# A change to a kernel

A Trainium2 kernel in raw Bass for eight cores. Each change is traced through the code before it is run; then its result is given, and at the end why.

## The inputs

From the reference program:

~~~python
kernel_name = 'mk_prb_d1_jaxref_1024_d9d627'
~~~

The reference program's inputs, by name, type and shape, before any split over the cores:

~~~text
L0_attn_x: float32 [16, 2048, 1024]
L0_attn_Wqkv: float32 [1024, 3072]
L0_attn_bqkv: float32 [3072]
L0_attn_Wproj: float32 [1024, 1024]
L0_attn_bproj: float32 [1024]
L0_attn_mapping: int32 [4096]
L0_ffn_w_gate: float32 [2816, 1024]
L0_ffn_w_up: float32 [2816, 1024]
L0_ffn_w_down: float32 [1024, 2816]
~~~

## The kernel

This version passes the check below. Parts that the changes do not touch are left out, as marked.

~~~python
import numpy as np
import ml_dtypes
import concourse.bass as bass
import concourse.mybir as mybir
from concourse.bass_utils import run_bass_kernel_spmd
from concourse.bass_core_rust import IndirectOffsetOnAxis
from contextlib import ExitStack
F32 = mybir.dt.float32
BF16 = mybir.dt.bfloat16
FP16 = mybir.dt.float16
I32 = mybir.dt.int32
U16 = mybir.dt.uint16
# ... lines 13 to 16 left out
SEQ = 2048
D = 1024
NT = SEQ // 128
NSEQ = 2
NTT = NSEQ * NT
H = 16
HP = H // 2
I3 = 3072
FI = 2816
NKC = D // 128
NIC = FI // 128
SCALE = 0.125
NSEG = 8
# ... lines 30 to 36 left out
GRID = 1.5 * 2.0 ** 32
VW = H * 65
PVG = 18
# ... lines 40 to 46 stand in the diff
CHUNKS = []
for _r in range(NKC):
    for _c0, _cw in ((0, 1024), (1024, 1024), (2048, 768)):
        CHUNKS.append(("d", _r, _c0, _cw))
for _r in range(NIC):
    CHUNKS.append(("g", _r, 0, 1024))
# ... lines 53 to 68 stand in the diff
    order += [("v", 0, kt, oc) for kt in range(4) for oc in range(2)]
    for j in range(NTT + 2):
        if j >= 2:
            order += [("p", j - 2, oc) for oc in range(2)]
        pair = j // 2 + 1
        if pair < NT:
            order += [("q", pair, 2 * (j % 2) + i) for i in range(2)]
# ... lines 76 to 85 stand in the diff
FILL = fill_order()
TURN = turn_order()
class Sem:
# ... lines 89 to 91 left out
    def inc(self, inst, n=1):
        inst.then_inc(self.h, n)
        self.v += n
        return self.v
def build_nc():
    nc = bass.Bass("TRN2", target_bir_lowering=False)
    xin = nc.dram_tensor("xin", [NSEQ * SEQ, D], F32, kind="ExternalInput").ap()
    Wqkv = nc.dram_tensor("Wqkv", [D, I3], F32, kind="ExternalInput").ap()
    Wproj = nc.dram_tensor("Wproj", [D, D], F32, kind="ExternalInput").ap()
    bvp = nc.dram_tensor("bvp", [2, D], F32, kind="ExternalInput").ap()
# ... lines 102 to 104 left out
    mrow = nc.dram_tensor("mrow", [2, D], I32, kind="ExternalInput").ap()
    wg = nc.dram_tensor("wg", [FI, D], F32, kind="ExternalInput").ap()
    wu = nc.dram_tensor("wu", [FI, D], F32, kind="ExternalInput").ap()
    wd = nc.dram_tensor("wd", [D, FI], F32, kind="ExternalInput").ap()
# ... lines 109 to 112 left out
    out = nc.dram_tensor("out", [NSEQ * SEQ, D], F32, kind="ExternalOutput").ap()
    partial_dram = nc.dram_tensor("partial_dram", [NSEQ * SEQ, D], F32, kind="Internal").ap()
    wdq_dram = nc.dram_tensor("wdq_dram", [D, FI], BF16, kind="Internal").ap()
    kd = [nc.dram_tensor(f"kd{s}", [(NSEG + 1) * 128, 512], BF16, kind="Internal").ap() for s in range(NSEQ)]
    vd = [nc.dram_tensor(f"vd{s}", [(NSEG + 1) * 64, VW], BF16, kind="Internal").ap() for s in range(NSEQ)]
# ... lines 118 to 120 left out
    O_D = O_W1 + 45056
    O_Q = O_D + 45056
    O_P = O_Q + 16384
    O_R = O_P + 16384
    O_END = 229344
    class Region:
        def __init__(self, start, end):
            self.at, self.end = start, end
        def place(self, name, shape, dt):
            n = 1
            for d in shape[1:]:
                n *= d
            n *= {F32: 4, I32: 4, BF16: 2, FP16: 2, U16: 2, I16: 2}[dt]
            o = self.at
            self.at += (n + 31) // 32 * 32
            assert self.at <= self.end, (name, self.at, self.end)
            return nc.alloc_sbuf_tensor_at(name, shape, dt, offset=o)
    r0 = Region(O_W0, O_W1)
    wgT = [r0.place("wgT0", [128, NKC, HU], BF16)]
    wuT = [r0.place("wuT0", [128, NKC, HU], BF16)]
    r1 = Region(O_W1, O_D)
    wgT.append(r1.place("wgT1", [128, NKC, HU], BF16))
# ... lines 143 to 149 stand in the diff
    iota = rz.place("iota", [128, 2], F32)
    mix = rz.place("mix", [128, 20], I32)
    sgi = rz.place("sgi", [1, 32], I32)
    sgb = rz.place("sgb", [1, 32], BF16)
    rk = Region(O_W1, O_D)
    Wk_sb = rk.place("Wk_sb", [128, NKC, D], BF16)
    Wv_sb = rk.place("Wv_sb", [128, NKC, D], BF16)
    xnTk = [None, rk.place("xnTk1", [128, NKC, 512], BF16)]
    vst = [rk.place(f"vst{i}", [128, HP, 65], BF16) for i in range(3)]
    ra = Region(O_D, O_Q)
    QT = [ra.place(f"QT{i}", [128, NKC, 256], BF16) for i in range(2)]
    Kb = [ra.place(f"Kb{i}", [128, 2, 512], BF16) for i in range(2)]
    Vb = [ra.place(f"Vb{i}", [128, VW], BF16) for i in range(3)]
    ssub = ra.place("ssub", [128, 1024], F32)
# ... lines 164 to 176 stand in the diff
    xn = [rr.place(f"xn{i}", [128, D], BF16) for i in range(2)]
    wrow = [rr.place(f"wrow{i}", [128, D], F32) for i in range(3)]
    wki = rr.place("wki", [128, D], I16)
    wc = [rr.place(f"wc{i}", [128, D], U16) for i in range(2)]
    rows = rr.place("rows", [128, D], BF16)
# ... lines 182 to 184 left out
    xidx = rr.place("xidx", [128, 40], I32)
# ... lines 186 to 192 left out
    FREE = rr.at
# ... lines 194 to 200 left out
    rx = Region(O_R, O_R + 4096)
    xqT = [rx.place(f"xqT{i}", [128, NKC, 128], BF16) for i in range(2)]
    rx = Region(O_R + 8192, O_R + 20480)
    xb = [rx.place(f"xb{i}", [128, D], F32) for i in range(2)]
    xc = [rx.place(f"xc{i}", [128, D], U16) for i in range(2)]
    rq, rp = Region(O_Q, O_P), Region(O_P, O_R)
    sg = [rq.place("sg0", [128, HU], F32), rp.place("sg1", [128, HU], F32)]
    su = [rq.place("su0", [128, HU], F32), rp.place("su1", [128, HU], F32)]
    xki = rq.place("xki", [128, D], I16)
    hki = rp.place("hki", [128, HU], I16)
    rh = Region(O_R + 4096, O_R + 8192)
# ... lines 212 to 214 left out
    rb = Region(O_R + 20480, O_END)
    pp = [rb.place(f"pp{i}", [128, D], F32) for i in range(2)]
    hc = [rb.place(f"hc{i}", [128, HU], U16) for i in range(2)]
    hqT = [rb.place(f"hqT{i}", [128, HB, 128], BF16) for i in range(3)]
    assert rb.at <= FREE
    with ExitStack() as st:
        psb = lambda n, s, d: st.enter_context(nc.psum_tensor(n, s, d))
        mksem = lambda n: Sem(st.enter_context(nc.semaphore(n)))
# ... lines 223 to 225 left out
        acc = [psb(f"acc{i}", [128, 512], F32) for i in range(2)]
        psG = [psS[:, 0:512], psS[:, 512:1024], psT[:].bitcast(F32)]
        psV = [psPV[:, 512 * i:512 * (i + 1)] for i in range(3)]
        psD = [acc[0][:], acc[1][:]]
        blocks = lambda ap: ap.rearrange("p (g s) -> p g s", s=16)
        spread = lambda ap, nb: ap.rearrange("p g -> p g ()").broadcast_to((128, nb, 16))
        h64 = lambda ap: ap.rearrange("p (g d) -> p g d", d=64)
        ld_ix, ld_sg, ld_c, ld_mr = mksem("ld_ix"), mksem("ld_sg"), mksem("ld_c"), mksem("ld_mr")
        ld_row, ld_wk, ld_wv, ld_wq, ld_wp = [mksem("ld_" + n) for n in ("row", "wk", "wv", "wq", "wp")]
# ... lines 235 to 246 stand in the diff
        v_ld = [mksem(f"v_ld{i}") for i in range(3)]
        s_pe, s_max, s_sub, s_exp = [mksem("s_" + n) for n in ("pe", "max", "sub", "exp")]
        pv_pe, pv_eps, pv_rcp, pv_ev = [mksem("pv_" + n) for n in ("pe", "eps", "rcp", "ev")]
        w_ld = [mksem(f"w_ld{i}") for i in range(3)]
        w_am, w_sc, w_rc, w_v, w_k, w_vh, w_rnd, w_out = [
            mksem("w_" + n) for n in ("am", "sc", "rc", "v", "k", "vh", "rnd", "out")]
        w_tr = [mksem(f"w_tr{i}") for i in range(2)]
        wd_tr = mksem("wd_tr")
        xld = [mksem(f"xld{i}") for i in range(2)]
        pld = [mksem(f"pld{i}") for i in range(2)]
        padd = [mksem(f"padd{i}") for i in range(2)]
        ost = [mksem(f"ost{i}") for i in range(2)]
        xqt = [mksem(f"xqt{i}") for i in range(2)]
        hqt = [mksem(f"hqt{i}") for i in range(3)]
        gate_done, up_done, down_u = mksem("gate_done"), mksem("up_done"), mksem("down_u")
        silu_ev, copy_ev, h_k, h_vh = mksem("silu_ev"), mksem("copy_ev"), mksem("h_k"), mksem("h_vh")
        x_bn, x_ag, x_e, x_p, x_rs, x_n = [mksem("x_" + n) for n in ("bn", "ag", "e", "p", "rs", "n")]
        x_am, x_sc, x_rc, x_v, x_k, x_vh, x_rnd, x_out = [
            mksem("x_" + n) for n in ("am", "sc", "rc", "v", "k", "vh", "rnd", "out")]
        h_mul, h_am, h_sc, h_rc, h_v, h_rnd, h_out = [
            mksem("h_" + n) for n in ("mul", "am", "sc", "rc", "v", "rnd", "out")]
        resid = mksem("resid")
        NU = 2 * NTT
# ... lines 270 to 282 stand in the diff
                        if c >= 3:
                            sync.wait_ge(w_k.h, c - 2)
                        w_ld[c % 3].inc(sync.dma_start(
                            out=wrow[c % 3][:, 0:cw],
                            in_=src[128 * r:128 * (r + 1), c0:c0 + cw]), 16)
                    if c >= 2:
# ... lines 289 to 293 left out
                                out=wdq_dram[128 * r:128 * (r + 1), c0:c0 + cw],
                                in_=wc[b % 2][:, 0:cw].bitcast(BF16)), 16)
# ... lines 296 to 308 stand in the diff
                    if c in (NCH - 6, NCH - 4):
                        t = (c - (NCH - 6)) // 2
                        sync.wait_ge(ln_ap.h, len(NORM))
                        xld[t].inc(sync.dma_start(out=xb[t][:], in_=xin[128 * t:128 * (t + 1), :]), 16)
                for t in range(2):
                    sync.wait_ge(x_out.h, t + 1)
                    if t == 0:
                        sync.wait_ge(fill_pe.h, FILL[("q", NT - 2, 3)] + 1)
                    xqt[t].inc(sync.dma_start_transpose(out=xqT[t][:], in_=xc[t][:].bitcast(BF16)), 16)
                    sync.wait_ge(x_k.h, t + 1)
                    xld[t].inc(sync.dma_start(out=xb[t][:], in_=xin[128 * (t + 2):128 * (t + 3), :]), 16)
                sync.wait_ge(w_tr[0].h, moved(NWD - 2))
                sync.wait_ge(w_tr[1].h, moved(NWD - 1))
                sync.wait_ge(fill_ev.h, FILL[("p", NTT - 1, 1)] + 1)
# ... lines 323 to 332 left out
                for s in range(0, NU + 5):
                    if s % 2 == 1:
                        t = (s + 5) // 2
                        if 4 <= t < NTT:
                            sync.wait_ge(x_k.h, t - 1)
                            xld[t % 2].inc(sync.dma_start(out=xb[t % 2][:], in_=xin[128 * t:128 * (t + 1), :]), 16)
# ... lines 339 to 364 left out
            def _(pool):
                def gather_x(e):
# ... lines 367 to 391 stand in the diff
                def norm_scale(e):
                    n = NORM[e]
                    mv, o = lnst[n % 2], lnr[n % 2]
                    pool.wait_ge(ln_ag.h, n + 1)
                    if n >= 2:
                        pool.wait_ge(ln_ap.h, n - 1)
                    ln_e.inc(pool.tensor_scalar(o[:, 2:3], mv[:, 13:14], 1e-5, None, ALU.add))
                    pool.wait_ge(ln_e.h, n + 1)
                    ln_p.inc(pool.tensor_tensor(o[:, 0:1], o[:, 2:3], mhalf[:], ALU.pow))
                    pool.wait_ge(ln_p.h, n + 1)
                    ln_rs.inc(pool.tensor_scalar(o[:, 1:2], mv[:, 12:13], o[:, 0:1], -1.0, ALU.mult, ALU.mult))
                def x_scale(t):
# ... lines 404 to 407 left out
                    x_e.inc(pool.tensor_scalar(o[:, 2:3], mv[:, 13:14], 1e-5, None, ALU.add))
                    pool.wait_ge(x_e.h, t + 1)
# ... lines 410 to 470 stand in the diff
                        x_scale(1)
                for s in range(0, NU):
# ... lines 473 to 477 left out
                    if s % 2 == 1:
                        pool.wait_ge(pld[r % 2].h, 16 * (r // 2 + 1))
                        padd[r % 2].inc(pool.dma_start(out=pp[r % 2][:], in_=xin[128 * r:128 * (r + 1), :],
                                                       accum_op=ALU.add), 16)
            @blk.tensor
            def _(pe):
                def turn_x(e):
                    n, t = TURN[e], NORM[e]
                    pe.wait_ge(ln_ap.h, t + 1)
                    if n >= 1:
                        pe.wait_ge(turn_ev.h, n)
                    m = None
                    for c in range(NKC):
                        m = pe.transpose(psT[:, 128 * c:128 * (c + 1)], xn[t % 2][:, 128 * c:128 * (c + 1)], ident[:])
                    assert turn_pe.v == n
                    turn_pe.inc(m)
# ... lines 494 to 502 left out
                def bank(n):
                    if n >= 2:
                        pe.wait_ge(fill_ev.h, n - 1)
                    assert fill_pe.v == n, (fill_pe.v, n)
                    return acc[n % 2]
                def keys(seq, hp):
                    if seq == 0 and hp == 0:
                        pe.wait_ge(ld_wk.h, 16 * NKC)
                    if hp == 0:
                        pe.wait_ge(turn_ev.h, TURN[("k", 4 * seq + 3)] + 1)
                    a = bank(FILL[("kt", seq, hp)])
                    m = None
                    for k in range(NKC):
                        m = pe.matmul(a[:], Wk_sb[:, k, 128 * hp:128 * (hp + 1)], xnTk[seq][:, k, :],
                                      start=(k == 0), stop=(k == NKC - 1))
                    fill_pe.inc(m)
                def values(seq, kt, oc):
                    if seq == 0 and kt == 0 and oc == 0:
                        pe.wait_ge(ld_wv.h, 16 * NKC)
                        pe.wait_ge(ld_row.h, 16)
                        pe.wait_ge(mk_ok.h, 1)
                    a = bank(FILL[("v", seq, kt, oc)])
                    pe.matmul(a[:], sel[:, 256:384], rows[:, 512 * oc:512 * (oc + 1)], start=True, stop=False)
                    m = None
                    for k in range(NKC):
                        m = pe.matmul(a[:], xnTk[seq][:, k, 128 * kt:128 * (kt + 1)],
                                      Wv_sb[:, k, 512 * oc:512 * (oc + 1)], start=False, stop=(k == NKC - 1))
                    fill_pe.inc(m)
                def queries(pair, f):
                    if pair == 0 and f == 0:
                        pe.wait_ge(ld_wq.h, 16 * NKC)
# ... lines 534 to 543 left out
                def scores(j):
                    b, pair = j % 2, j // 2
                    pe.wait_ge(k_ld[b].h, 32 * (j // 2 + 1))
                    pe.wait_ge(fill_ev.h, FILL[("q", pair, 3)] + 1)
# ... lines 548 to 553 left out
                    mask = rows[:, 64 * (j % NT):64 * (j % NT) + 64].rearrange("p q -> p () q").broadcast_to((128, HP, 64))
                    for par in range(2):
                        pe.matmul(h64(psS[:, 512 * par:512 * (par + 1)]), sel[:, 0:128], mask, start=True, stop=False)
                    m = None
                    for hp in range(HP):
                        for half in range(2):
                            for par in range(2):
                                m = pe.matmul(
                                    psS[64 * half:64 * half + 64, 512 * par + 64 * hp:512 * par + 64 * hp + 64],
                                    Kb[b][64 * par:64 * par + 64, half, 64 * hp:64 * hp + 64],
                                    QT[pair % 2][64 * par:64 * par + 64, hp, 128 * b + 64 * half:128 * b + 64 * half + 64],
                                    start=False, stop=(hp == HP - 1))
                    s_pe.inc(m)
                def weigh(j):
# ... lines 568 to 581 left out
                    pv_pe.inc(m)
                def project(j, oc):
                    if j == 0 and oc == 0:
                        pe.wait_ge(ld_wp.h, 16 * NKC)
                    if oc == 0:
                        pe.wait_ge(turn_ev.h, TURN[("a", j)] + 1)
                    a = bank(FILL[("p", j, oc)])
                    pe.matmul(a[:], sel[:, 128:256], rows[:, 512 * oc:512 * (oc + 1)], start=True, stop=False)
                    m = None
                    for c in range(NKC):
                        m = pe.matmul(a[:], atT[j % 2][:, c, :], Wp_sb[:, c, 512 * oc:512 * (oc + 1)],
                                      start=False, stop=(c == NKC - 1))
                    fill_pe.inc(m)
                pe.wait_ge(ld_c.h, 80)
                pe.wait_ge(sg_ok.h, 1)
# ... lines 597 to 622 stand in the diff
                    pair = j // 2 + 1
                    if pair < NT:
                        queries(pair, 2 * (j % 2))
                        queries(pair, 2 * (j % 2) + 1)
                    for e in more_fills(j):
                        if e[0] == "kt":
                            keys(e[1], e[2])
                        else:
                            values(e[1], e[2], e[3])
                    if j >= 1:
                        turn_a(j - 1)
                for s in range(NU + 3):
                    if s < NU:
# ... lines 636 to 644 left out
                        for c, (i0, iw) in enumerate(UCH):
# ... lines 646 to 648 left out
                            elif g == 0:
                                pe.wait_ge(s_sub.h, NTT)
                            elif g == 2:
# ... lines 652 to 660 left out
                            elif g == 0:
# ... lines 662 to 671 left out
                    if u >= 0:
# ... lines 673 to 676 left out
                        if u == 0:
                            pe.wait_ge(wd_tr.h, 16 * NKC)
                            pe.wait_ge(fill_ev.h, len(FILL))
                        m = None
                        for oc in range(2):
                            for k in range(HB):
                                m = pe.matmul(psD[oc], hqT[u % 3][:, k, :],
                                              wdT[:, HB * half + k, 512 * oc:512 * (oc + 1)],
# ... lines 685 to 687 left out
            def _(act):
                def quant(c):
                    cw = CHUNKS[c][3]
                    act.wait_ge(w_v.h, c + 1)
                    w_k.inc(act.activation(wki[:, 0:cw], wrow[c % 3][:, 0:cw], AF.Copy, scale=QS14, bias=-0.5))
                    act.wait_ge(w_k.h, c + 1)
                    if c >= 2:
                        act.wait_ge(w_tr[c % 2].h, moved(c - 2))
                    w_vh.inc(act.activation(wc[c % 2][:, 0:cw].bitcast(FP16), wki[:, 0:cw], AF.Copy,
                                            scale=C_MUL, bias=C_ADD))
                def apply(e):
                    n = NORM[e]
                    act.wait_ge(ln_rs.h, n + 1)
                    if n >= 2:
                        act.wait_ge(turn_pe.h, TURN[NORMED[n - 2]] + 1)
                    ln_ap.inc(act.activation(xn[n % 2][:], raw_x(e)[:], AF.Identity,
                                             bias=lnr[n % 2][:, 1:2], scale=lnr[n % 2][:, 0:1]))
                def untwist_x(e):
                    n, t = TURN[e], e[1]
                    if e[0] == "k":
                        dst = xnTk[t // 4][:, :, 128 * (t % 4):128 * (t % 4 + 1)]
                    else:
                        dst = xnT[(t // 2) % 2][:, :, 128 * (t % 2):128 * (t % 2 + 1)]
                        if t >= 4:
                            act.wait_ge(fill_pe.h, FILL[("q", t // 2 - 2, 3)] + 1)
                    act.wait_ge(turn_pe.h, n + 1)
                    assert turn_ev.v == n
                    turn_ev.inc(act.copy(dst, psT[:].rearrange("p (c t) -> p c t", t=128)))
                def untwist_a(j):
                    n = TURN[("a", j)]
                    act.wait_ge(turn_pe.h, n + 1)
                    if j >= 2:
                        act.wait_ge(fill_pe.h, FILL[("p", j - 2, 1)] + 1)
                    assert turn_ev.v == n
                    turn_ev.inc(act.copy(atT[j % 2][:], psT[:].rearrange("p (c t) -> p c t", t=128)))
                def key_out(seq, hp):
# ... lines 724 to 749 stand in the diff
                    if f == 0 and pair >= 2:
                        act.wait_ge(s_pe.h, 2 * (pair - 1))
                    assert fill_ev.v == n
                    act.activation(QT[pair % 2][:, 2 * f, :], acc[n % 2][:, 0:256], AF.Identity,
                                   bias=bq_sb[:, 2 * f:2 * f + 1], scale=1.0)
                    fill_ev.inc(act.activation(QT[pair % 2][:, 2 * f + 1, :], acc[n % 2][:, 256:512], AF.Identity,
                                               bias=bq_sb[:, 2 * f + 1:2 * f + 2], scale=1.0))
                def exponent(j):
                    act.wait_ge(s_sub.h, j + 1)
                    if j >= 2:
                        act.wait_ge(pv_pe.h, j - 1)
                    s_exp.inc(act.activation(sexp[j % 2][:], ssub[:], AF.Exp, scale=SCALE))
                def project_out(j):
                    for oc in range(2):
                        n = FILL[("p", j, oc)]
                        act.wait_ge(fill_pe.h, n + 1)
                        if j >= 2 and oc == 0:
                            act.wait_ge(p_st[j % 2].h, 16 * (j // 2))
                        assert fill_ev.v == n
                        fill_ev.inc(act.copy(po[j % 2][:, 512 * oc:512 * (oc + 1)], acc[n % 2][:]))
                    act.wait_ge(fill_ev.h, FILL[("p", j, 1)] + 1)
# ... lines 771 to 787 left out
                ld_c.inc(act.dma_start(out=onesr[:], in_=ones_in[:, :]), 16)
                ld_c.inc(act.dma_start(out=iota[:], in_=iota_in[:, :]), 16)
# ... lines 790 to 860 stand in the diff
                        quant(now[0])
                    pair = j // 2 + 1
                    if pair < NT:
                        query_out(pair, 2 * (j % 2))
                        query_out(pair, 2 * (j % 2) + 1)
                    for e in more_fills(j):
                        if e[0] == "kt":
                            key_out(e[1], e[2])
# ... lines 869 to 881 left out
                for s in range(0, NU + 2):
# ... lines 883 to 891 left out
                    if hq_now:
# ... lines 893 to 895 left out
                        elif u == 0:
# ... lines 897 to 901 left out
                    if s < NU:
                        for c, (i0, iw) in enumerate(UCH):
# ... lines 904 to 917 left out
            def _(dve):
# ... lines 919 to 956 left out
                def norm_stats(e):
                    n = NORM[e]
# ... lines 959 to 966 stand in the diff
                    ln_bn.inc(dve.bn_stats(st_[:, 6:12], x[:, 512:1024]))
                def norm_aggr(e):
                    n = NORM[e]
                    dve.wait_ge(ln_bn.h, 2 * (n + 1))
                    ln_ag.inc(dve.bn_aggr(lnst[n % 2][:, 12:14], lnst[n % 2][:, 0:12]))
                def score_max(j):
                    dve.wait_ge(s_pe.h, j + 1)
                    s_max.inc(dve.tensor_reduce(smax[:], h64(psS[:]), AX.X, ALU.max))
                def score_sub(j):
# ... lines 976 to 978 left out
                    s_sub.inc(dve.tensor_tensor(h64(ssub[:]), h64(psS[:]),
# ... lines 980 to 983 left out
                def weight_sum(j):
                    dve.wait_ge(pv_pe.h, j + 1)
# ... lines 986 to 1028 left out
                ix_ok.inc(dve.tensor_scalar(xidx[:, 0:20], mix[:], 2047.0, 0.0, ALU.min, ALU.add))
                ix_ok.inc(dve.tensor_scalar(xidx[:, 20:40], mix[:], 2047.0, 2048.0, ALU.min, ALU.add))
# ... lines 1031 to 1034 left out
                dve.wait_ge(sg_int.h, 1)
                sg_ok.inc(dve.tensor_scalar_min(sgb[:], sgi[:], float(NSEG)))
                dve.memset(kzero[:], 0.0)
# ... lines 1038 to 1044 stand in the diff
                dve.wait_ge(mk_f.h, 1)
                dve.wait_ge(zero_ok.h, 1)
                mk_ok.inc(dve.tensor_scalar(rows[0:2, :], mrf[:], 1.0, -8e9, ALU.min, ALU.mult))
                dve.wait_ge(sg_ps.h, 1)
                dve.wait_ge(ld_c.h, 80)
                kv_ix.inc(dve.tensor_scalar(kgi[:], psS[:, 0:32], 128.0, iota[:, 0:1], ALU.mult, ALU.add))
                sgp = psS[:, 0:32].rearrange("p (j h) -> p j h", h=2)
# ... lines 1052 to 1059 stand in the diff
                    for n in behind.get(c, []):
                        norm_stats(NORMED[n])
                        norm_aggr(NORMED[n])
                left = False
                for j in range(NTT + 1):
# ... lines 1065 to 1080 left out
                        weight_recip(j - 1)
                    if now:
# ... lines 1083 to 1094 stand in the diff
                        w_rescale(now[0])
                        w_recip(now[1])
                        w_divide(now[1])
                    if j < NTT and now and now[-1] == NCH - 1:
                        left = True
                    elif left:
# ... lines 1101 to 1118 left out
                for s in range(0, NU + 4):
                    r = (s - 5) // 2
                    if s % 2 == 1 and 0 <= r < NTT:
                        dve.wait_ge(down_u.h, 2 * (r + 1))
                        dve.wait_ge(padd[r % 2].h, 16 * (r // 2 + 1))
                        for oc in range(2):
                            resid.inc(dve.tensor_add(pp[r % 2][:, 512 * oc:512 * (oc + 1)], psD[oc],
                                                     pp[r % 2][:, 512 * oc:512 * (oc + 1)]))
# ... lines 1127 to 1176 left out
def kernel(L0_attn_x, L0_attn_Wqkv, L0_attn_bqkv, L0_attn_Wproj, L0_attn_bproj,
# ... lines 1178 to 1183 left out
    consts = dict(
        Wqkv=np.ascontiguousarray(np.asarray(L0_attn_Wqkv, np.float32)),
        bvp=np.ascontiguousarray(np.stack([bproj, bqkv[2 * D:3 * D]])),
        bqk=np.ascontiguousarray(bqkv[0:2 * D].reshape(2 * NKC, 128).T),
        Wproj=np.ascontiguousarray(np.asarray(L0_attn_Wproj, np.float32)),
# ... lines 1189 to 1208 left out
~~~

## The check

Each version is built for the chip and then run in the instruction-level simulator with its race detector on. The run must end, and the outputs must be finite and agree with the reference within bounds. A version can fail by a data race, a semaphore race, a deadlock, NaN or inf, wrong values, a read of memory that it has not written, or a refusal by the build. The simulator fills memory that was never written with NaN and refuses most reads of bytes that still belong to an earlier tile.

## Change 1, to the kernel above

~~~diff
--- before.py
+++ after.py
@@ -40,7 +40,8 @@
 NKT = 8
 def norm_order():
     order = [("k", i) for i in range(4)] + [("q", j) for j in range(4)]
-    order += [("k", i) for i in range(4, NKT)] + [("q", j) for j in range(4, NTT)]
+    order += [("q", 4), ("k", 4), ("k", 5), ("q", 5), ("k", 6), ("k", 7)]
+    order += [("q", j) for j in range(6, NTT)]
     return {e: n for n, e in enumerate(order)}
 NORM = norm_order()
 NORMED = list(NORM)
@@ -53,16 +54,23 @@
     CHUNKS.append(("u", _r, 0, 1024))
 NCH = len(CHUNKS)
 NWD = 3 * NKC
-NPRO = 13
+NPRO = 11
 CHUNK_END = [min(NCH, NPRO + ((j + 1) * (NCH - NPRO) + 30) // (NTT - 1)) for j in range(NTT)]
 def slot_chunks(j):
     return list(range(CHUNK_END[j - 1] if j else NPRO, CHUNK_END[j]))
+MORE = [("kt", 1, hp) for hp in range(HP)] + [("v", 1, kt, oc) for kt in range(4) for oc in range(2)]
 def more_fills(j):
-    if j < 4:
-        return [("kt", 1, 2 * j), ("kt", 1, 2 * j + 1)]
+    if j < 2:
+        return []
     if j < 8:
-        return [("v", 1, j - 4, 0), ("v", 1, j - 4, 1)]
-    return []
+        return MORE[2 * (j - 2):2 * (j - 2) + 2]
+    return MORE[j + 4:j + 5]
+def turned_in(j):
+    first = {0: [("q", 4), ("k", 4), ("k", 5)], 1: [("q", 5), ("k", 6), ("k", 7)]}
+    return first.get(j, [("q", j + 4)] if j + 4 < NTT else [])
+def normed_in(j):
+    first = {0: [("k", 6), ("k", 7)], 1: [("q", 6), ("q", 7)]}
+    return first.get(j, [("q", j + 6)] if j + 6 < NTT else [])
 def fill_order():
     order = [("kt", 0, hp) for hp in range(HP)]
     order += [("q", 0, f) for f in range(4)]
@@ -76,10 +84,9 @@
         order += more_fills(j)
     return {e: n for n, e in enumerate(order)}
 def turn_order():
-    order = NORMED[0:NKT + 4]
+    order = NORMED[0:8]
     for j in range(NTT + 1):
-        if j + 4 < NTT:
-            order.append(("q", j + 4))
+        order += turned_in(j)
         if j >= 1:
             order.append(("a", j - 1))
     return {e: n for n, e in enumerate(order)}
@@ -143,7 +150,7 @@
     wuT.append(r1.place("wuT1", [128, NKC, HU], BF16))
     wdT = Region(O_D, O_Q).place("wdT", [128, NIC, D], BF16)
     rz = Region(O_W0, O_W1)
-    xgk = [rz.place(f"xgk{i}", [128, D], F32) for i in range(NKT)]
+    xgk = [rz.place(f"xgk{i}", [128, D], F32) for i in range(8)]
     ktst = rz.place("ktst", [128, NSEG, HP, 64], BF16)
     kzero = rz.place("kzero", [128, 512], BF16)
     onesr = rz.place("onesr", [1, 128], BF16)
@@ -164,13 +171,14 @@
     sexp = [ra.place(f"sexp{i}", [128, 1024], BF16) for i in range(2)]
     atk = [ra.place(f"atk{i}", [128, PVG * 64], BF16) for i in range(2)]
     atT = [ra.place(f"atT{i}", [128, NKC, 128], BF16) for i in range(2)]
+    xnTk[0] = Region(ra.at, ra.at + 8192).place("xnTk0", [128, NKC, 512], BF16)
     po = [ra.place(f"po{i}", [128, D], F32) for i in range(2)]
+    vst.append(ra.place("vst3", [128, HP, 65], BF16))
     rkx = Region(O_D, O_Q)
     mri = rkx.place("mri", [2, D], I32)
     mrf = rkx.place("mrf", [2, D], F32)
     Wq_sb = Region(O_Q, O_P).place("Wq_sb", [128, NKC, D], BF16)
     Wp_sb = Region(O_P, O_R).place("Wp_sb", [128, NKC, D], BF16)
-    xnTk[0] = Region(O_P, O_R).place("xnTk0", [128, NKC, 512], BF16)
     rr = Region(O_R, O_END)
     xnT = [rr.place(f"xnT{i}", [128, NKC, 256], BF16) for i in range(2)]
     xg = [rr.place(f"xg{i}", [128, D], F32) for i in range(2)]
@@ -235,12 +243,13 @@
         ix_ok, sg_int, sg_ok, sg_ps, kv_ix = [mksem(n) for n in ("ix_ok", "sg_int", "sg_ok", "sg_ps", "kv_ix")]
         zero_ok, mk_f, mk_ok, vst_ok = [mksem(n) for n in ("zero_ok", "mk_f", "mk_ok", "vst_ok")]
         xk_ld = [mksem(f"xk_ld{i}") for i in range(NKT)]
+        xq_ld = [mksem(f"xq_ld{i}") for i in range(4)]
         xg_ld = [mksem(f"xg_ld{i}") for i in range(2)]
         ln_bn, ln_ag, ln_e, ln_p, ln_rs, ln_ap = [mksem("ln_" + n) for n in ("bn", "ag", "e", "p", "rs", "ap")]
         turn_pe, turn_ev = mksem("turn_pe"), mksem("turn_ev")
         fill_pe, fill_ev = mksem("fill_pe"), mksem("fill_ev")
-        kt_st = mksem("kt_st")
-        v_st = [mksem(f"v_st{i}") for i in range(3)]
+        kt_st = [mksem(f"kt_st{i}") for i in range(2)]
+        v_st = [mksem(f"v_st{i}") for i in range(4)]
         z_st = mksem("z_st")
         p_st = [mksem(f"p_st{i}") for i in range(2)]
         k_ld = [mksem(f"k_ld{i}") for i in range(2)]
@@ -270,13 +279,23 @@
         UCH = [(0, 512), (512, 512), (1024, 384)]
         moved = lambda c: 16 * (c // 2 + 1)
         def raw_x(e):
-            return xgk[e[1]] if e[0] == "k" else xg[e[1] % 2]
+            if e[0] == "k":
+                return xgk[e[1] % 4]
+            return xgk[4 + e[1]] if e[1] < 4 else xg[e[1] % 2]
         def value_store(seq, kt, oc):
             return 8 * seq + 2 * kt + oc
+        v_stored = lambda seq: 16 * 2 * (seq + 1)
         with nc.Block() as blk:
             @blk.sync
             def _(sync):
                 for c in range(NCH + 2):
+                    if c == 3:
+                        sync.wait_ge(vst_ok.h, 1)
+                        for seq in range(NSEQ):
+                            z_st.inc(sync.dma_start(out=kd[seq][NSEG * 128:, :], in_=kzero[:]), 16)
+                            for oc in range(2):
+                                z_st.inc(sync.dma_start(out=vd[seq][NSEG * 64:, 520 * oc:520 * (oc + 1)],
+                                                        in_=vst[0][0:64, :, :].rearrange("p h e -> p (h e)")), 16)
                     if c < NCH:
                         kind, r, c0, cw = CHUNKS[c]
                         src = {"d": wd, "g": wg, "u": wu}[kind]
@@ -296,13 +315,14 @@
                         else:
                             dst = (wgT if kind == "g" else wuT)[r // HB]
                             if b == NWD:
-                                sync.wait_ge(ln_ap.h, NKT + 4)
-                                sync.wait_ge(kt_st.h, 32)
+                                sync.wait_ge(ln_ap.h, NORM[("k", NKT - 1)] + 1)
+                                sync.wait_ge(kt_st[0].h, 32)
+                                sync.wait_ge(kt_st[1].h, 32)
                                 sync.wait_ge(z_st.h, 96)
                             if b == NWD + 2 * HB:
                                 sync.wait_ge(fill_pe.h, FILL[("v", 1, 3, 1)] + 1)
-                                for i in range(3):
-                                    sync.wait_ge(v_st[i].h, 16 * len(range(i, 16, 3)))
+                                for i in range(4):
+                                    sync.wait_ge(v_st[i].h, v_stored(1))
                             w_tr[b % 2].inc(sync.dma_start_transpose(
                                 out=dst[:, :, 128 * (r % HB):128 * (r % HB + 1)],
                                 in_=wc[b % 2][:].bitcast(BF16)), 16)
@@ -367,25 +387,30 @@
                     if e[0] == "k":
                         t = e[1]
                         col = 20 * (t // 4) + 16 + t % 4
+                        if t >= 4:
+                            pool.wait_ge(ln_ap.h, NORM[("k", t - 4)] + 1)
                         xk_ld[t].inc(pool.indirect_dma_start(
-                            xgk[t][:], None, xin[:, :], IndirectOffsetOnAxis(xidx[:, col:col + 1], 0)), 16)
+                            xgk[t % 4][:], None, xin[:, :], IndirectOffsetOnAxis(xidx[:, col:col + 1], 0)), 16)
                     else:
                         q = e[1]
                         col = 20 * (q // NT) + q % NT
-                        if q >= 2:
+                        if q >= 6:
                             pool.wait_ge(ln_ap.h, NORM[("q", q - 2)] + 1)
-                        xg_ld[q % 2].inc(pool.indirect_dma_start(
-                            xg[q % 2][:], None, xin[:, :], IndirectOffsetOnAxis(xidx[:, col:col + 1], 0)), 16)
-                def gather_kv(j):
+                        ld = xq_ld[q] if q < 4 else xg_ld[q % 2]
+                        ld.inc(pool.indirect_dma_start(
+                            raw_x(e)[:], None, xin[:, :], IndirectOffsetOnAxis(xidx[:, col:col + 1], 0)), 16)
+                def gather_k(j):
                     seq, jj = j // NT, j % NT
                     if j >= 2:
                         pool.wait_ge(s_pe.h, j - 1)
-                    if j >= 3:
-                        pool.wait_ge(pv_pe.h, j - 2)
                     for half in range(2):
                         k_ld[j % 2].inc(pool.indirect_dma_start(
                             Kb[j % 2][:, half, :], None, kd[seq][:, :],
                             IndirectOffsetOnAxis(kgi[:, 2 * jj + half:2 * jj + half + 1], 0)), 16)
+                def gather_v(j):
+                    seq, jj = j // NT, j % NT
+                    if j >= 3:
+                        pool.wait_ge(pv_pe.h, j - 2)
                     v_ld[j % 3].inc(pool.indirect_dma_start(
                         Vb[j % 3][:], None, vd[seq][:, :],
                         IndirectOffsetOnAxis(vgi[:, jj:jj + 1], 0)), 16)
@@ -410,61 +435,76 @@
                     x_p.inc(pool.tensor_tensor(o[:, 0:1], o[:, 2:3], mhalf[:], ALU.pow))
                     pool.wait_ge(x_p.h, t + 1)
                     x_rs.inc(pool.tensor_scalar(o[:, 1:2], mv[:, 12:13], o[:, 0:1], -1.0, ALU.mult, ALU.mult))
-                for c in range(NKC):
+                for c in range(4):
                     ld_wk.inc(pool.dma_start(out=Wk_sb[:, c, :], in_=Wqkv[128 * c:128 * (c + 1), D:2 * D]), 16)
                 pool.wait_ge(ix_ok.h, 2)
                 for i in range(4):
                     gather_x(("k", i))
+                for c in range(4, NKC):
+                    ld_wk.inc(pool.dma_start(out=Wk_sb[:, c, :], in_=Wqkv[128 * c:128 * (c + 1), D:2 * D]), 16)
                 gather_x(("q", 0))
                 gather_x(("q", 1))
+                for c in range(4):
+                    ld_wq.inc(pool.dma_start(out=Wq_sb[:, c, :], in_=Wqkv[128 * c:128 * (c + 1), 0:D]), 16)
+                norm_scale(("k", 0))
+                norm_scale(("k", 1))
+                for c in range(4, NKC):
+                    ld_wq.inc(pool.dma_start(out=Wq_sb[:, c, :], in_=Wqkv[128 * c:128 * (c + 1), 0:D]), 16)
+                norm_scale(("k", 2))
+                norm_scale(("k", 3))
+                gather_x(("q", 2))
+                gather_x(("q", 3))
                 pool.wait_ge(zero_ok.h, 1)
                 ld_row.inc(pool.dma_start(out=rows[2:4, :], in_=bvp[:, :]), 16)
                 for c in range(NKC):
-                    ld_wq.inc(pool.dma_start(out=Wq_sb[:, c, :], in_=Wqkv[128 * c:128 * (c + 1), 0:D]), 16)
-                norm_scale(("k", 0))
-                norm_scale(("k", 1))
-                for c in range(NKC):
                     ld_wv.inc(pool.dma_start(out=Wv_sb[:, c, :], in_=Wqkv[128 * c:128 * (c + 1), 2 * D:3 * D]), 16)
-                norm_scale(("k", 2))
-                norm_scale(("k", 3))
                 norm_scale(("q", 0))
-                gather_x(("q", 2))
                 norm_scale(("q", 1))
-                gather_x(("q", 3))
-                for i in range(4, NKT):
-                    gather_x(("k", i))
+                gather_x(("q", 4))
+                gather_x(("k", 4))
+                gather_x(("k", 5))
+                gather_x(("q", 5))
                 norm_scale(("q", 2))
                 norm_scale(("q", 3))
-                gather_x(("q", 4))
-                gather_x(("q", 5))
-                for i in range(4, NKT):
-                    norm_scale(("k", i))
-                norm_scale(("q", 4))
-                norm_scale(("q", 5))
                 pool.wait_ge(kv_ix.h, 3)
                 pool.wait_ge(z_st.h, 96)
-                pool.wait_ge(kt_st.h, 16)
-                for i in range(3):
-                    pool.wait_ge(v_st[i].h, 16 * len(range(i, 8, 3)))
-                gather_kv(0)
-                pool.wait_ge(fill_pe.h, FILL[("v", 0, 3, 1)] + 1)
-                for c in range(NKC):
+                pool.wait_ge(kt_st[0].h, 16)
+                pool.wait_ge(kt_st[1].h, 16)
+                gather_k(0)
+                gather_x(("k", 6))
+                gather_x(("k", 7))
+                for c in range(4):
+                    ld_wp.inc(pool.dma_start(out=Wp_sb[:, c, :], in_=Wproj[128 * c:128 * (c + 1), :]), 16)
+                norm_scale(("q", 4))
+                norm_scale(("k", 4))
+                for i in range(4):
+                    pool.wait_ge(v_st[i].h, v_stored(0))
+                gather_v(0)
+                for c in range(4, NKC):
                     ld_wp.inc(pool.dma_start(out=Wp_sb[:, c, :], in_=Wproj[128 * c:128 * (c + 1), :]), 16)
                 gather_x(("q", 6))
+                norm_scale(("k", 5))
+                norm_scale(("q", 5))
                 for j in range(NTT):
                     if j + 1 < NTT:
                         if j + 1 == NT:
-                            pool.wait_ge(kt_st.h, 32)
-                            for i in range(3):
-                                pool.wait_ge(v_st[i].h, 16 * len(range(i, 16, 3)))
+                            for i in range(2):
+                                pool.wait_ge(kt_st[i].h, 32)
+                            for i in range(4):
+                                pool.wait_ge(v_st[i].h, v_stored(1))
                         pool.wait_ge(s_max.h, j + 1)
+                        gather_k(j + 1)
                         if j >= 1:
                             pool.wait_ge(pv_pe.h, j)
-                        gather_kv(j + 1)
+                        gather_v(j + 1)
+                    if j < 2:
+                        for e in normed_in(j):
+                            norm_scale(e)
                     if j + 7 < NTT:
                         gather_x(("q", j + 7))
-                    if j + 6 < NTT:
-                        norm_scale(("q", j + 6))
+                    if j >= 2:
+                        for e in normed_in(j):
+                            norm_scale(e)
                     if j == NTT - 4:
                         x_scale(0)
                     if j == NTT - 2:
@@ -597,26 +637,31 @@
                 sg_ps.inc(pe.matmul(psS[:, 0:32], onesr[0:1, :], sgb[0:1, :], start=True, stop=True))
                 for i in range(4):
                     turn_x(("k", i))
-                for hp in range(HP):
+                for hp in range(4):
                     keys(0, hp)
                 turn_x(("q", 0))
+                for hp in range(4, 6):
+                    keys(0, hp)
                 turn_x(("q", 1))
+                for hp in range(6, HP):
+                    keys(0, hp)
                 for f in range(4):
                     queries(0, f)
-                for kt in range(4):
+                turn_x(("q", 2))
+                for kt in range(2):
                     values(0, kt, 0)
                     values(0, kt, 1)
-                turn_x(("q", 2))
                 turn_x(("q", 3))
-                for i in range(4, NKT):
-                    turn_x(("k", i))
+                for kt in range(2, 4):
+                    values(0, kt, 0)
+                    values(0, kt, 1)
                 for j in range(NTT + 1):
                     if j < NTT:
                         scores(j)
                     if j >= 1:
                         weigh(j - 1)
-                    if j + 4 < NTT:
-                        turn_x(("q", j + 4))
+                    for e in turned_in(j):
+                        turn_x(e)
                     if j >= 2:
                         project(j - 2, 0)
                         project(j - 2, 1)
@@ -724,26 +769,28 @@
                     n = FILL[("kt", seq, hp)]
                     act.wait_ge(fill_pe.h, n + 1)
                     if seq == 1 and hp == 0:
-                        act.wait_ge(kt_st.h, 16)
+                        act.wait_ge(kt_st[0].h, 16)
+                        act.wait_ge(kt_st[1].h, 16)
                     assert fill_ev.v == n
                     fill_ev.inc(act.activation(ktst[:, :, hp, :], acc[n % 2][:].rearrange("p (s i) -> p s i", i=64),
                                                AF.Identity, bias=bq_sb[:, NKC + hp:NKC + hp + 1], scale=1.0))
-                    if hp == HP - 1:
+                    if hp % 4 == 3:
+                        h0 = hp - 3
                         act.wait_ge(fill_ev.h, n + 1)
-                        kt_st.inc(act.dma_start(
-                            out=kd[seq][0:NSEG * 128, :].rearrange("(s p) c -> p s c", p=128),
-                            in_=ktst[:].rearrange("p s h i -> p s (h i)")), 16)
+                        kt_st[hp // 4].inc(act.dma_start(
+                            out=kd[seq][0:NSEG * 128, 64 * h0:64 * (hp + 1)].rearrange("(s p) c -> p s c", p=128),
+                            in_=ktst[:, :, h0:hp + 1, :].rearrange("p s h i -> p s (h i)")), 16)
                 def value_out(seq, kt, oc):
                     n, i = FILL[("v", seq, kt, oc)], value_store(seq, kt, oc)
                     act.wait_ge(fill_pe.h, n + 1)
-                    if i >= 3:
-                        act.wait_ge(v_st[i % 3].h, 16 * (i // 3))
+                    if i >= 4:
+                        act.wait_ge(v_st[i % 4].h, 16 * (i // 4))
                     assert fill_ev.v == n
-                    fill_ev.inc(act.copy(vst[i % 3][:, :, 0:64], h64(acc[n % 2][:])))
+                    fill_ev.inc(act.copy(vst[i % 4][:, :, 0:64], h64(acc[n % 2][:])))
                     act.wait_ge(fill_ev.h, n + 1)
-                    v_st[i % 3].inc(act.dma_start(
+                    v_st[i % 4].inc(act.dma_start(
                         out=vd[seq][128 * kt:128 * (kt + 1), 520 * oc:520 * (oc + 1)],
-                        in_=vst[i % 3][:].rearrange("p h e -> p (h e)")), 16)
+                        in_=vst[i % 4][:].rearrange("p h e -> p (h e)")), 16)
                 def query_out(pair, f):
                     n = FILL[("q", pair, f)]
                     act.wait_ge(fill_pe.h, n + 1)
@@ -790,71 +837,67 @@
                 ld_mr.inc(act.dma_start(out=mri[:], in_=mrow[:, :]), 16)
                 ld_c.inc(act.dma_start(out=bq_sb[:], in_=bqk[:, :]), 16)
                 act.wait_ge(ld_c.h, 80)
-                for i in range(3):
-                    quant(i)
-                    apply(("k", i))
-                    untwist_x(("k", i))
+                quant(0)
+                apply(("k", 0))
+                apply(("k", 1))
+                untwist_x(("k", 0))
+                apply(("k", 2))
+                untwist_x(("k", 1))
                 apply(("k", 3))
+                untwist_x(("k", 2))
                 untwist_x(("k", 3))
-                act.wait_ge(vst_ok.h, 1)
-                for seq in range(NSEQ):
-                    z_st.inc(act.dma_start(out=kd[seq][NSEG * 128:, :], in_=kzero[:]), 16)
-                    for oc in range(2):
-                        z_st.inc(act.dma_start(out=vd[seq][NSEG * 64:, 520 * oc:520 * (oc + 1)],
-                                               in_=vst[0][0:64, :, :].rearrange("p h e -> p (h e)")), 16)
+                apply(("q", 0))
+                key_out(0, 0)
+                quant(1)
+                key_out(0, 1)
+                apply(("q", 1))
+                key_out(0, 2)
+                key_out(0, 3)
+                untwist_x(("q", 0))
+                quant(2)
+                key_out(0, 4)
+                key_out(0, 5)
+                apply(("q", 2))
+                untwist_x(("q", 1))
+                key_out(0, 6)
                 quant(3)
-                apply(("q", 0))
-                for hp in range(3):
-                    key_out(0, hp)
+                key_out(0, 7)
+                query_out(0, 0)
+                query_out(0, 1)
+                apply(("q", 3))
+                query_out(0, 2)
+                query_out(0, 3)
                 quant(4)
-                apply(("q", 1))
-                for hp in range(3, 6):
-                    key_out(0, hp)
-                quant(5)
-                for hp in range(6, HP):
-                    key_out(0, hp)
-                untwist_x(("q", 0))
-                untwist_x(("q", 1))
-                quant(6)
-                apply(("q", 2))
-                for f in range(4):
-                    query_out(0, f)
+                untwist_x(("q", 2))
+                apply(("q", 4))
                 act.wait_ge(z_st.h, 96)
-                quant(7)
-                apply(("q", 3))
                 value_out(0, 0, 0)
                 value_out(0, 0, 1)
+                quant(5)
                 value_out(0, 1, 0)
-                quant(8)
                 value_out(0, 1, 1)
+                untwist_x(("q", 3))
+                apply(("k", 4))
+                quant(6)
                 value_out(0, 2, 0)
                 value_out(0, 2, 1)
-                quant(9)
+                quant(7)
                 value_out(0, 3, 0)
                 value_out(0, 3, 1)
-                untwist_x(("q", 2))
-                untwist_x(("q", 3))
-                apply(("k", 4))
-                untwist_x(("k", 4))
-                quant(10)
-                apply(("k", 5))
-                untwist_x(("k", 5))
-                quant(11)
-                apply(("k", 6))
-                untwist_x(("k", 6))
-                apply(("k", 7))
-                untwist_x(("k", 7))
-                apply(("q", 4))
+                quant(8)
+                quant(9)
                 for j in range(NTT + 1):
                     now = slot_chunks(j) if j < NTT else []
                     if j == 0 or slot_chunks(j - 1):
                         quant((CHUNK_END[j - 1] if j else NPRO) - 1)
                     if j < NTT:
-                        if j + 5 < NTT:
+                        if j >= 2 and j + 5 < NTT:
                             apply(("q", j + 5))
                         exponent(j)
-                    if j + 4 < NTT:
-                        untwist_x(("q", j + 4))
+                    for i, e in enumerate(turned_in(j)):
+                        untwist_x(e)
+                        if j < 2 and 10 + 3 * j + i < 15:
+                            apply(NORMED[10 + 3 * j + i])
                     if j >= 2:
                         project_out(j - 2)
                     if len(now) == 2:
@@ -959,8 +1002,10 @@
                     st_, x = lnst[n % 2], raw_x(e)
                     if e[0] == "k":
                         dve.wait_ge(xk_ld[e[1]].h, 16)
+                    elif e[1] < 4:
+                        dve.wait_ge(xq_ld[e[1]].h, 16)
                     else:
-                        dve.wait_ge(xg_ld[e[1] % 2].h, 16 * (e[1] // 2 + 1))
+                        dve.wait_ge(xg_ld[e[1] % 2].h, 16 * (e[1] // 2 - 1))
                     if n >= 2:
                         dve.wait_ge(ln_rs.h, n - 1)
                     ln_bn.inc(dve.bn_stats(st_[:, 0:6], x[:, 0:512]))
@@ -1038,7 +1083,8 @@
                 dve.memset(vst[0][:, :, 0:64], 0.0)
                 dve.memset(vst[0][:, :, 64:65], 1.0)
                 dve.memset(vst[1][:, :, 64:65], 1.0)
-                vst_ok.inc(dve.memset(vst[2][:, :, 64:65], 1.0))
+                dve.memset(vst[2][:, :, 64:65], 1.0)
+                vst_ok.inc(dve.memset(vst[3][:, :, 64:65], 1.0))
                 dve.wait_ge(ld_mr.h, 16)
                 mk_f.inc(dve.tensor_scalar(mrf[:], mri[:], -2047.0, 0.0, ALU.add, ALU.max))
                 chunk(0)
@@ -1052,8 +1098,7 @@
                 kv_ix.inc(dve.tensor_scalar(vgi[0:64, :], sgp[0:64, :, 0], 64.0, iota[0:64, 1:2], ALU.mult, ALU.add))
                 kv_ix.inc(dve.tensor_scalar(vgi[64:128, :], sgp[64:128, :, 1], 64.0, iota[64:128, 1:2],
                                             ALU.mult, ALU.add))
-                behind = {0: [0], 1: [1], 2: [2, 3], 3: [4], 4: [5], 5: [6], 6: [7],
-                          8: [8], 9: [9], 10: [10], 11: [11], 12: [12, 13]}
+                behind = {0: [0, 1, 2, 3], 1: [4, 5], 2: [6], 3: [7], 5: [8], 6: [9], 8: [10], 9: [11]}
                 for c in range(NPRO):
                     if c >= 1:
                         chunk(c)
@@ -1083,12 +1128,12 @@
                         w_divide(now[0])
                     if j >= 1:
                         attend_out(j - 1)
-                    if j + 6 < NTT:
-                        norm_stats(("q", j + 6))
+                    for e in normed_in(j):
+                        norm_stats(e)
                     if len(now) == 2:
                         w_absmax(now[1])
-                    if j + 6 < NTT:
-                        norm_aggr(("q", j + 6))
+                    for e in normed_in(j):
+                        norm_aggr(e)
                     if len(now) == 2:
                         w_round(now[0])
                         w_scale(now[1])
~~~

### Trace

1. The hunks in order.
- `norm_order`: order becomes k0-3, q0-3, q4, k4, k5, q5, k6, k7, q6 onward, indices 0 to 39.
- `NPRO` goes from 13 to 11. `MORE`, `more_fills`, `turned_in` and `normed_in` reschedule fills, turns and norms. `turn_order` follows.
- SBUF: `xnTk0` moves from O_P onto the bytes of `po`; `vst3` is added after `po`; `xgk` is still eight tiles.
- Semaphores: `xq_ld` (4), `kt_st` (2), `v_st` (4). `raw_x` puts k on `xgk[t%4]` and q0-3 on `xgk[4+q]`.
- Sync: zero stores move here at c == 3; new waits stand at b == 24 and b == 46.
- Pool: gathers split into `gather_k` and `gather_v`; the `Wp_sb` wait on values goes.
- PE, ACT and DVE: prologues reordered; `kt_st` stores in halves; `behind` is new.

2. Space in O_D..O_Q, 45056 bytes. QT 8192, Kb 4096, Vb 6240, ssub 4096, sexp 4096, atk 4608 and atT 4096 make 35424. `po` adds 8192, giving 43616; `vst3` is 1040 rounded to 1056, giving 44672. It fits, and `xnTk0` (8*512*2 = 8192) lies exactly on the two `po` tiles.

3. Can `po` overwrite `xnTk0` too early? `project_out(0)` runs at j = 2 and waits for `fill_pe` of ("p",0,0), issued after every `values(0,...)`. Matmuls complete in program order (TensorE page of the Trainium skill), so the reads are finished. The old `Wp_sb` wait protected `xnTk0` in O_P; that tile has left, so dropping the wait exposes nothing.

4. `mri` and `mrf` cover QT0 and QT1. `query_out(0,0)` writes QT0 after `apply(("k",0))`, whose statistics come after `mk_ok` in DVE order. `vst3` lies past both tiles.

5. Does any index order disagree? ACT applies k0-3, q0-3, q4, k4 in the prologue. At j = 0 `NORMED[10..12]` = k5, q5, k6; at j = 1 `NORMED[13]`, `[14]` = k7, q6, and i = 2 gives 15, excluded. At j = 2 `apply(("q", 7))` is index 15. Pool scales k0-3, q0-3, q4, k4, k5, q5, then k6, k7, then q6, q7, then q8. DVE takes 0-11 from `behind`, then the same lists. All three match.

6. Turns: PE does k0-3, q0, q1, q2, q3, then q4, k4, k5 at j = 0, q5, k6, k7, a0 at j = 1, then q6, a1. ACT untwists in that order. `TURN` agrees.

7. Fills: j = 2 takes `MORE[0:2]`, j = 5 `MORE[6:8]` (last keys), j = 7 `[10:12]`, j = 8 `[12:13]`, j = 11 `[15:16]`, j = 12 nothing. All 16 are issued once, after k7 is untwisted at j = 1.

8. Could the prologue deadlock? The chunk helper is left out; assume its step c needs `quant(c-1)`. DVE at c = 0 does statistics 0-3; number 3 needs `ln_rs` 2, which Pool gives after `ln_ap` imposes nothing on n < 2. `quant(1)` on ACT follows `key_out(0,0)` and `apply(q0)`; number 4 stands at c = 1, needing only `quant(0)`. `apply(q2)` follows `quant(2)`; number 6 stands at c = 2. `apply(q3)` needs number 7 at c = 3, hence `quant(2)`, earlier. Pool's `norm_scale(q2)` follows gathers k4 and k5, which need `ln_ap` 1 and 2.

9. Later prologue: Pool waits for both `kt_st` at 16, which need `key_out(0,7)` behind `quant(3)`; chunk 3 asks only for `quant(2)`. `apply(q4)` needs number 8 at c = 5, hence `quant(4)`, placed earlier. `apply(k4)` needs number 9 at c = 6, hence `quant(5)`, also earlier. The `v_st` wait comes after `norm_scale(k4)`, and value stores need only quants 6 and 7. Numbers 10 and 11 follow quants 7 and 8. ACT does quants 0-9 and number 10 at j = 0. No cycle appears.

10. First trips: at j = 0 ACT's `apply(k6)` waits for `ln_rs` 13. Pool reaches `norm_scale(k6)` after `s_max` 1, and needs `ln_ap` 11, met by k5 in the same ACT trip. DVE's statistics 12 and 13 precede `w_round(now[0])`, so the later `quant(11)` is not in the chain. `norm_scale(k7)` needs `ln_ap` 12, met by `apply(q5)`. At j = 1 number 15 needs `ln_rs` 14 and q7's gather, issued at the end of Pool's j = 0. `apply(q6)` needs `ln_rs` 15, given before `norm_scale(q7)`. At j = 2 gather q9 needs `ln_ap` 16, met at the start of ACT's trip.

11. Slot reuse: gather k4 into `xgk[0]` waits for `ln_ap` of k0, which follows the DVE read through `ln_rs`. q4 and q5 are the first users of `xg`; q6 waits for q4. Counts `16 * (q//2 - 1)` give 16 for q4 and 32 for q6, matching the gathers.

12. Who writes the ones column of `vst3`? DVE does, with `vst_ok` on that memset. ACT lost its own `vst_ok` wait; it now waits for `z_st` 96, and sync issues those six stores only after `vst_ok`. 6*16 = 96. The same wait protects `vst0` from `value_out(0,0,0)`.

13. Stores: 16 values over four slots give 64 = `v_stored(1)` and 32 = `v_stored(0)`. A third store on a slot follows ACT's wait for 32, so increments do not mix. Each `kt_st` gets 16 per sequence; the first half's DMA reads head pairs 0-3 while ACT writes head pairs 4-7, disjoint elements. ("kt",1,0) waits for both at 16 before reusing `ktst`. Merging "h i" over four adjacent head pairs is contiguous, and partitions stay in dim 0.

14. Sync at b == 24 waits for `ln_ap` 14 and both `kt_st` at 32. CHUNK_END is 26 for j = 7, so `quant(26)`, which needs that move, is at j = 8; the keys end at j = 5. All readers of `xgk` (q0-3, k0-7) are below index 14. b == 46 blocks `quant(48)`, j = 20; the last value is at j = 11. Chunks alternate g and u, so 46 is the first write to O_W1. `wdT` over `vst3` comes later still.

15. `gather_k` keeps `s_pe` for Kb, and `gather_v` keeps `pv_pe` for Vb. `gather_k(0)` waits for `kv_ix`, `z_st` and both key halves; `gather_v(0)` adds all `v_st`. At j = 15 the second sequence waits for 32 and 64. The last slots stay regular: CHUNK_END[29] = 67, CHUNK_END[30] = 68.

16. Weighing: nothing printed fails. The left-out chunk helper and the origin of `zero_ok` remain unseen. The riskiest new access is `xnTk0` on the `po` bytes, closed by `project_out`'s wait on `fill_pe`; next is `vst3`'s ones column, closed by `act.wait_ge(z_st.h, 96)`. The forecast is a pass.

Verdict before the run: it passes the check (chance of passing: 86 in 100).

### Result

The version passed the check. It also gave the right result on a Trainium2 chip.

## Why change 1 passed

A near version deadlocked:

~~~text
DeadlockException: Deadlock detected!
simulate(): machine quiescent with 5 timeline(s) still parked — deadlock:
  Core 0: ACT waits for PL, PL waits for ACT.
  Core 0: ACT is stuck at I-12424 (EventSemaphore, just before kernel.py:744): ln_rs (Sem136) is 14 and must be >= 15. PL I-1139 (TensorScalarPtr, kernel.py:427) would add 1, but comes 9 instructions after I-1130, where PL is stuck; 25 more instructions would add to it.
  Core 0: PL is stuck at I-1130 (EventSemaphore, just before kernel.py:400): ln_ap (Sem137) is 14 and must be >= 15. ACT I-12426 (Activation, kernel.py:744) would add 1, but comes 2 instructions after I-12424, where ACT is stuck; 25 more instructions would add to it.
[cut]
~~~

From that version to this one:

~~~diff
--- before.py
+++ after.py
@@ -498,8 +498,12 @@
                             pool.wait_ge(pv_pe.h, j)
                         gather_v(j + 1)
+                    if j < 2:
+                        for e in normed_in(j):
+                            norm_scale(e)
                     if j + 7 < NTT:
                         gather_x(("q", j + 7))
-                    for e in normed_in(j):
-                        norm_scale(e)
+                    if j >= 2:
+                        for e in normed_in(j):
+                            norm_scale(e)
                     if j == NTT - 4:
                         x_scale(0)
~~~

The place most easily broken is Pool's order at j = 1. There `gather_x(("q", 8))` waits for `ln_ap` at `NORM[("q", 6)] + 1` = 15, because q8 reuses `xg[0]` from q6. That count comes from ACT's `apply(("q", 6))`, which waits for `ln_rs` 15, and `norm_scale(("q", 6))` gives that count on Pool in the same trip. Under `if j < 2:` the scale runs first. `norm_scale(("q", 7))`, also ahead of the gather, needs only `ln_ap` 14 from k7 and the statistics of q7, which was gathered at j = 0.

The near version put the gather first. Its message fits: ACT needs `ln_rs` 15 and has 14; Pool, at I-1130, needs `ln_ap` 15 and has 14; I-1139, which would raise `ln_rs`, comes nine instructions later on Pool. The tile is q8: the message puts Pool's wait just before line 400, the gather in the `else` branch of `gather_x`, and `NORM[("q", q - 2)] + 1` is 15 only for q = 8.

From j = 2 the gather may go first: q9 needs `ln_ap` 16, from `apply(("q", 7))`, whose `ln_rs` 16 was given at j = 1.

The rule comes from the code and the message: on one queue, a wait must not stand ahead of the instruction its count depends on. The simulator found no race, and the chip run was right.

The trace in hindsight. The forecast was right, and step 10 decided it. It put `norm_scale(k6)`, then q6 and q7, in order, with `apply(q6)` needing `ln_rs` 15. It never set out the wait of gather q8 for `ln_ap` 15 at j = 1, the one that locks the near version; it went from q7's gather to q9's, so the closure is partial. Step 16 ranked the `po` bytes as the riskiest access instead.

Recounted numbers hold: 44672 bytes, `CHUNK_END` 26, 67 and 68, `MORE` slices, thresholds 12, 14 and 16. 

Steps 8 and 9 assumed the left-out chunk helper, and step 14's remark on `wdT` rests on unprinted order. The pass settles those doubts for this run, and the doubt over `zero_ok`.

To carry over. When a change reorders slot gathers and the steps that consume them on one queue, list each trip's waits in issue order and check that none needs a count that depends on a later instruction of the same queue, above all in the trips where an irregular prologue meets the steady loop.
